# A change to a kernel

A Trainium2 kernel in Tile for eight cores. Each change is traced through the code before it is run; then its result is given, and at the end why.

## The inputs

The reference program's inputs, by name, type and shape, before any split over the cores:

~~~text
x: bfloat16 [16, 192, 64, 64]
L0_conv_ln1_w: bfloat16 [192]
L0_conv_ln1_b: bfloat16 [192]
L0_conv_in_proj_w: bfloat16 [384, 192]
L0_conv_in_proj_b: bfloat16 [384]
L0_conv_dw_k: bfloat16 [192, 1, 3, 3]
L0_conv_le_k: bfloat16 [192, 1, 3, 3]
L0_conv_decay_logits: bfloat16 [4, 192]
L0_conv_mix_logits: bfloat16 [4, 192]
L0_conv_input_scale: bfloat16 [4, 192]
L0_conv_bn_w: bfloat16 [192]
L0_conv_bn_b: bfloat16 [192]
L0_conv_out_proj_w: bfloat16 [192, 192]
L0_conv_out_proj_b: bfloat16 [192]
L0_conv_ln2_w: bfloat16 [192]
L0_conv_ln2_b: bfloat16 [192]
L0_conv_fc1_w: bfloat16 [768, 192]
L0_conv_fc1_b: bfloat16 [768]
L0_conv_fc2_w: bfloat16 [192, 768]
L0_conv_fc2_b: bfloat16 [192]
L1_conv_w1: bfloat16 [48, 192]
L1_conv_gamma: bfloat16 [48]
L1_conv_beta: bfloat16 [48]
L1_conv_running_mean: bfloat16 [48]
L1_conv_running_var: bfloat16 [48]
L1_conv_w2: bfloat16 [1728, 48]
L1_conv_b2: bfloat16 [1728]
L1_conv_bias: bfloat16 [192]
~~~

## The kernel

This version passes the check below. Parts that the changes do not touch are left out, as marked.

~~~python
import numpy as np
import concourse.bass as bass
from concourse import mybir
from concourse.libnrt import PhysicalAddress, get_fabric, logical_to_physical_core_id
BF = mybir.dt.bfloat16
F32 = mybir.dt.float32
AF = mybir.ActivationFunctionType
O = mybir.AluOpType
AX = mybir.AxisListType
C, C2, HID, NPIX = 192, 384, 768, 4096
PRE = "L0_conv_"
def input_shard_spec():
    return {}
def view(ap, off, dims):
    return bass.AP(tensor=ap.tensor, offset=ap.offset + off, ap=[list(ap.ap[0])] + [list(d) for d in dims])
def dram(t, off, dims):
    return bass.AP(tensor=t.tensor if hasattr(t, "tensor") else t, offset=off, ap=[list(d) for d in dims])
def const_table():
    t = np.zeros((128, 176), np.float32)
    t[:, 0:128] = np.eye(128)
    t[:64, 128] = 1
    t[64:, 129] = 1
# ... lines 23 to 36 left out
PERIOD_A1 = """
    ip0:0 sm:3 xna:1 ip1:0 r:3 GT0:0 xnb:1 Pt0:0 bc:2 GT1:0 sb:5 Pt1:0 ip2:0 bs:2 sa:5 ip3:0 GT2:0 st:4
    Pt2:0 Pt3:0 GT3:0
"""
# ... lines 41 to 43 left out
PERIOD = """
    fa0:0 GA1:1 opA0:1 G0:0 fb0:0 x1A0:1 opA1:1 G1:0 X2A1:-1 oC0:-1 x1A1:1 t1:-2 oC1:-1 X2A0:-1 sA0:1
    opC:1 sA1:1 X2C:-1 fa1:0 t2:-2 pl:-1 hb:-1 x1C:1 sC:1 up:-1 tr0:2 G2:0 us:-1 c2:-2 bu:-1 fb1:0
    fc2A0:0 halo:-1 G3:0 stats:1 fc2A1:0 GA0:2 sm:1 fa2:0 c1:-2 rr:1 fc2A2:0 G4:0 fb2:0 gc:-1 gate:-1
    bcA0:1 G5:0 bcC:1 nA0:1 fc2A3:0 nC:1 taps:-1 fc2A4:0 wA:-1 bcA1:1 t0:-1 fc2A5:0 nA1:1 tr1:2 c0:-1
"""
TAPS = ((0, 0), (0, 1), (0, 2), (1, 0))
def mask_of(a, b):
    return get_fabric().get_dma_mask(a.rid, int(a.se_id), b.rid, int(b.se_id))
def kernel(tc, ins, outs):
    nc = tc.nc
    V, S, T, G, SY = nc.vector, nc.scalar, nc.tensor, nc.gpsimd, nc.sync
    out = outs[0][:, :, :, :].rearrange("b c h w -> b c (h w)")
    x = ins["x"][:, :, :, :].rearrange("b c h w -> b c (h w)")
    P = lambda n: ins[PRE + n]
    Q = lambda n: ins["L1_conv_" + n]
    def mm(o, l, r, start=True, stop=True):
        T.matmul(o, l, r, start=start, stop=stop, skip_group_check=True)
    pid = nc.partition_id()
    table = nc.inline_tensor(const_table())
    pools = {}
    def openp(name, kind="sb", **kw):
        c = (tc.sbuf_pool if kind == "sb" else tc.psum_pool)(name=name, bufs=1, reuse_waits="tile", **kw)
        p = c.__enter__()
        pools[name] = c
        return p
    def closep(name):
        pools.pop(name).__exit__(None, None, None)
    def tl(pool, shape, dt, name, bufs=1):
        return pool.tile(shape, dt, name=name, tag=name, bufs=bufs)
    cst = openp("cst")
    pA = openp("pA", side="right")
    cf = tl(cst, [128, 176], F32, "cf")
    G.dma_start(cf[:], table[:])
    cb = tl(cst, [128, 176], BF, "cb")
    V.tensor_copy(cb[:], cf[:])
    ident, identf = cb[:, 0:128], cf[:, 0:128]
    ones_b = cb[:, 168:169]
    Pt = tl(pA, [128, 96, 2, 66], BF, "Pt")
    GT = tl(pA, [128, 8, 3, 32, 2, 8], BF, "GT")
    S1 = [tl(pA, [128, 32 * 198], BF, f"S1_{i}") for i in range(2)]
    S2a = [tl(pA, [128, 2, 16 * 132], BF, f"S2a_{i}") for i in range(2)]
    S2d = [tl(pA, [128, 2, 16 * 128], BF, f"S2d_{i}") for i in range(2)]
    SVs = {}
    G.memset(Pt[:, :, :, 0:1], 0.0)
    G.memset(Pt[:, :, :, 65:66], 0.0)
    D1 = nc.dram_tensor("D1", [64 + C * 198 + 64], BF, kind="Internal")
    D2a = nc.dram_tensor("D2a", [64 + C * 132 + 64], BF, kind="Internal")
    D2d = nc.dram_tensor("D2d", [C * 128 + 64], BF, kind="Internal")
    DV = nc.dram_tensor("DV", [96 * 512], BF, kind="Internal")
    WTA = tl(cst, [128, 2, 2, 96], BF, "WTA")
    WTB = tl(cst, [128, 2, 2, 96], BF, "WTB")
    G.memset(WTB[64:128], 0.0)
    pf = tl(cst, [96, 2, 14], F32, "pf")
    wk = openp("wk", side="right")
    wloads = []
    def ldw(**kw):
        wloads.append(lambda: SY.dma_start(**kw))
    wo_raw = tl(wk, [96, 2, C], BF, "wo_raw")
    ldw(out=wo_raw[:], in_=P("out_proj_w")[:, :].rearrange("(b p) c -> p b c", p=96))
    f2raw = tl(wk, [96, 2, HID], BF, "f2raw")
    ldw(out=f2raw[:], in_=P("fc2_w")[:, :].rearrange("(b p) c -> p b c", p=96))
    f1raw = tl(wk, [128, 6, C], BF, "f1raw")
    ldw(out=f1raw[:], in_=P("fc1_w")[:, :].rearrange("(b p) c -> p b c", p=128))
    lw = tl(wk, [128, C], BF, "lw")
    lb = tl(wk, [128, C], BF, "lb")
    ldw(out=lw[:], in_=dram(P("ln2_w")[:], 0, [[0, 128], [1, C]]))
    ldw(out=lb[:], in_=dram(P("ln2_b")[:], 0, [[0, 128], [1, C]]))
    bi = tl(wk, [6, 128], BF, "bi")
    ldw(out=bi[:], in_=P("fc1_b")[:].rearrange("(b p) -> b p", p=128))
    w1r = tl(wk, [48, 256], BF, "w1r")
    ldw(out=w1r[:, 0:C], in_=Q("w1")[:, :])
    rows = tl(wk, [7, C], BF, "rows")
    for k, v in enumerate((P("out_proj_b"), P("fc2_b"), Q("bias"))):
        ldw(out=rows[k:k + 1], in_=v[:].unsqueeze(0))
    lrow = tl(wk, [4, 48], BF, "lrow")
    for k, n in enumerate(("gamma", "beta", "running_mean", "running_var")):
        ldw(out=lrow[k:k + 1], in_=Q(n)[:].unsqueeze(0))
    w2v = Q("w2")[:, :].rearrange("(c k) r -> c k r", k=9)
    b2v = Q("b2")[:].rearrange("(c k) -> c k", k=9)
    w2r = tl(wk, [128, 2, 4, 48], BF, "w2r")
    b2r = tl(wk, [128, 2, 4], BF, "b2r")
    ldw(out=w2r[:, 0], in_=w2v[0:128, 0:4])
    ldw(out=b2r[:, 0], in_=b2v[0:128, 0:4])
    for i in range(2):
        ldw(out=w2r[64 * i:64 * i + 64, 1], in_=w2v[128:192, 0:4])
        ldw(out=b2r[64 * i:64 * i + 64, 1], in_=b2v[128:192, 0:4])
    xs = openp("xs")
    psA = openp("psA", "ps")
    chunks = [(i, cidx) for i in range(2) for cidx in range(4)]
    xbuf = {}
    def load_x(n):
        i, cidx = chunks[n]
        xa = tl(xs, [128, 1024], BF, "xa", 7)
        xb = tl(xs, [128, 1024], BF, "xb", 7)
        sl = slice(cidx * 1024, cidx * 1024 + 1024)
        SY.dma_start(out=xa[:], in_=x[bass.ds(pid * 2 + i, 1), 0:128, sl].rearrange("o c t -> (o c) t"))
        SY.dma_start(out=xb[:], in_=x[bass.ds(pid * 2 + i, 1), 128:192, sl].to_broadcast([2, 64, 1024]))
        xbuf[n] = (xa, xb)
    load_x(0)
# ... lines 144 to 148 left out
    SY.dma_start(out=prm[8:12], in_=P("input_scale")[:, :])
    SY.dma_start(out=prm[12:13], in_=P("bn_w")[:].unsqueeze(0))
    SY.dma_start(out=prm[13:14], in_=P("bn_b")[:].unsqueeze(0))
    kt = tl(xs, [96, 2, 2, 9], BF, "kt")
    SY.dma_start(out=kt[:, 0], in_=P("dw_k")[:, :, :, :].rearrange("(h j) o a b -> j h (o a b)", j=96))
# ... lines 154 to 156 left out
    for k, n in enumerate(("ln1_w", "ln1_b")):
        S.dma_start(out=ln[:, 0, k:k + 1], in_=P(n)[0:128].unsqueeze(1))
        S.dma_start(out=ln[0:64, 1, k:k + 1], in_=P(n)[128:192].unsqueeze(1))
    brow = tl(xs, [65, C2], BF, "brow")
    S.dma_start(out=brow[64:65], in_=P("in_proj_b")[:].unsqueeze(0))
    for n in range(2, 7):
        load_x(n)
    for f in wloads:
        f()
    def inproj_weights():
# ... lines 167 to 169 left out
        jw = tl(xs, [128, 2], BF, "jw")
        V.tensor_scalar(jw[:, 0:1], lnf[:, 0:1], -1.0 / C, None, O.mult)
        V.tensor_scalar(jw[0:64, 1:2], lnf[0:64, 1:2], -1.0 / C, None, O.mult)
        dA = tl(xs, [128, 128], BF, "dA")
        dB = tl(xs, [64, 64], BF, "dB")
        V.tensor_scalar(dA[:], ident, lnf[:, 0:1], None, O.mult)
        V.tensor_scalar(dB[:], ident[0:64, 0:64], lnf[0:64, 1:2], None, O.mult)
        ra = tl(xs, [128, C2], BF, "ra")
        rb = tl(xs, [64, C2], BF, "rb")
        pa_ = tl(psA, [128, 2, 1024], BF, "bc")
        for b in range(3):
            T.transpose(pa_[:, 0, b * 128:b * 128 + 128], wraw[:, b, 0:128], ident)
        for b in range(3):
            T.transpose(pa_[0:64, 1, b * 128:b * 128 + 128], wraw[:, b, 128:192], ident)
        S.activation(ra[:], pa_[:, 0, 0:C2], AF.Copy, bias=0.0, scale=1.0)
        S.activation(rb[:], pa_[0:64, 1, 0:C2], AF.Copy, bias=0.0, scale=1.0)
        wst.update(dA=dA, dB=dB, jw=jw, ra=ra, rb=rb)
    wst = {}
    def WT_fold():
        dA, dB, jw, ra, rb = (wst[k] for k in ("dA", "dB", "jw", "ra", "rb"))
        po = tl(psA, [128, 4, 256], F32, "ip", 2)
        po = po[:].rearrange("p a b -> p (a b)")
        oA, oB = po[:, 0:C2], po[:, 512:512 + C2]
# ... lines 193 to 201 left out
    def WT_evac():
        oA, oB = wst["oA"], wst["oB"]
        V.tensor_copy(WTA[:], oA.rearrange("p (t h j) -> p h t j", t=2, h=2))
        S.activation(WTB[0:64], oB[0:64].rearrange("p (t h j) -> p h t j", t=2, h=2), AF.Copy, bias=0.0, scale=1.0)
        V.tensor_tensor(WTB[64:65], oB[64:65].rearrange("p (t h j) -> p h t j", t=2, h=2),
                        brow[64:65].rearrange("p (t h j) -> p h t j", t=2, h=2), O.add)
# ... lines 208 to 223 left out
        sm = tl(xs, [96, 2], F32, "sm")
# ... lines 225 to 227 left out
    def decay_tables():
        th, ti, ex, sm = (dk[k] for k in ("th", "ti", "ex", "sm"))
# ... lines 230 to 237 left out
        HV = xs.tile([96, 2, 2, 128], F32, name="HV", tag="HV", bufs=1)
# ... lines 239 to 254 left out
        HB = tl(xs, [96, 2, 128], BF, "HB")
        V.tensor_copy(HB[:], HV[:, 0])
        HW = tl(xs, [96, 128, 2, 2], BF, "HW")
# ... lines 258 to 281 left out
    def load_S1(q):
        k = q % 2
        SY.dma_start(out=S1[k][:], in_=dram(D1[:], 64 + 1 + 32 * q * 198, [[96 * 198, 2], [-1, 64], [1, 32 * 198]]))
    def load_S2(q):
        k = q % 2
        for h in range(2):
            c0 = 96 * h + 32 * q
            SY.dma_start(out=S2a[k][:, h], in_=dram(D2a[:], 64 + 1 + c0 * 132, [[16 * 132, 2], [-1, 64], [1, 16 * 132]]))
            SY.dma_start(out=S2d[k][:, h], in_=dram(D2d[:], 63 + c0 * 128, [[16 * 128, 2], [-1, 64], [1, 16 * 128]]))
    def load_SV(g):
        SVs[g] = tl(pA, [128, 8, 256], BF, "SV", 4)
        SY.dma_start(out=SVs[g][:], in_=dram(DV[:], g * 8 * 512, [[2, 128], [512, 8], [1, 256]]))
# ... lines 294 to 297 left out
    def small_var(st, n, eps, pool):
        t1 = tl(pool, [128, n], F32, "lt1", 2)
        V.tensor_scalar(t1[:], st[:, 0], 1.0 / C, None, O.mult)
        V.tensor_tensor(t1[:], t1[:], t1[:], O.mult)
        V.scalar_tensor_tensor(t1[:], st[:, 1], 1.0 / C, t1[:], O.mult, O.subtract)
        V.tensor_scalar(t1[:], t1[:], 0.0, eps, O.max, O.add)
        return t1
    def small_pow(t1, n, out_bf):
        G.tensor_tensor(out_bf, t1, cf[:, 169:170].to_broadcast([128, n]), O.pow)
    def small_r(st, n, eps, out_bf, pool):
        small_pow(small_var(st, n, eps, pool)[:], n, out_bf)
    def chunk(n):
        ops, t = {}, {}
        i, cidx = chunks[n]
        def op(f):
            ops[f.__name__] = f
            return f
        @op
        def sa():
            t["sa"] = tl(xs, [128, 1024], BF, "sa", 3)
            xa = xbuf[n][0]
            V.tensor_tensor(t["sa"][:], xa[:], xa[:], O.mult)
        @op
        def sb():
            xb = xbuf[n][1]
            V.tensor_tensor(xb[64:128], xb[64:128], xb[64:128], O.mult)
        @op
        def st():
            xa, xb = xbuf[n]
            p = t["st"] = tl(psA, [128, 2, 8], F32, "st")
            first = True
            for k, a in enumerate((xa, t["sa"])):
                for blk in range(8):
                    mm(p[:, k, blk:blk + 1], a[:, blk * 128:blk * 128 + 128], ones_b, start=first)
                    first = False
            for blk in range(8):
                mm(p[:, :, blk], xb[:, blk * 128:blk * 128 + 128], cb[:, 166:168], start=False)
        @op
        def sm():
            t["var"] = small_var(t["st"], 8, 1e-6, xs)
        @op
        def r():
            t["r"] = tl(xs, [128, 8], BF, "r", 3)
            small_pow(t["var"][:], 8, t["r"][:])
        @op
        def bc():
            p = t["bc"] = tl(psA, [128, 1024], F32, "bc")
            for blk in range(8):
                mm(p[:, blk * 128:blk * 128 + 128], t["r"][:, blk:blk + 1].to_broadcast([128, 128]), ident)
        @op
        def bs():
            t["bs"] = tl(xs, [128, 1024], BF, "bs", 2)
            S.activation(t["bs"][:], t["bc"][:], AF.Copy, bias=0.0, scale=1.0)
        @op
        def xna():
            t["xna"] = tl(xs, [128, 1024], BF, "xna", 2)
            V.tensor_tensor(t["xna"][:], xbuf[n][0][:], t["bs"][:], O.mult)
        @op
        def xnb_():
            V.tensor_tensor(xnb[n % 2][0:64, :], xbuf[n][1][0:64, :], t["bs"][0:64, :], O.mult)
        ops["xnb"] = xnb_
        def block(b4):
            h0 = cidx * 16 + b4 * 4
            def ip():
                p = t[f"ip{b4}"] = tl(psA, [128, 4, 256], F32, "ip", 2)
                for rr in range(4):
                    tk = slice((b4 * 4 + rr) * 64, (b4 * 4 + rr) * 64 + 64)
                    for h in range(2):
                        mm(p[64 * h:64 * h + 64, rr, 0:192], t["xna"][:, tk], WTA[:, h].rearrange("p t j -> p (t j)"), start=True, stop=False)
                    for h in range(2):
                        mm(p[64 * h:64 * h + 64, rr, 0:192], xnb[n % 2][:, tk], WTB[:, h].rearrange("p t j -> p (t j)"), start=False)
            def gt():
                S.activation(GT[:, h0 // 8, :, :, i, h0 % 8:h0 % 8 + 4].rearrange("p q j r -> p (q j) r"),
                             t[f"ip{b4}"][:, :, 96:192].rearrange("p r j -> p j r"), AF.Sigmoid, bias=0.0, scale=1.0)
            def pt():
                S.activation(Pt[:, :, i, 1 + h0:5 + h0], t[f"ip{b4}"][:, :, 0:96].rearrange("p r j -> p j r"), AF.Copy, bias=0.0, scale=1.0)
            ops[f"ip{b4}"], ops[f"GT{b4}"], ops[f"Pt{b4}"] = ip, gt, pt
        for b4 in range(4):
            block(b4)
        return ops
    WO = tl(cst, [96, 2, C], BF, "WO")
    F1A = tl(cst, [128, 768], BF, "F1A")
    F1C = tl(cst, [128, 768], BF, "F1C")
    F2 = tl(cst, [128, 6, C], BF, "F2")
    f1b = tl(cst, [128, 6], F32, "f1b")
    W1 = tl(cst, [128, 2, 48], F32, "W1")
    B2f = tl(cst, [128, 2, 4], F32, "B2f")
    vec = tl(cst, [128, 2, 3], F32, "vec")
    W2 = tl(cst, [48, 2, 4, 128], BF, "W2")
    lf = tl(cst, [48, 4], F32, "lf")
    wf = tl(xs, [128, 6, 256], BF, "wf")
    fs = tl(xs, [128, 6], F32, "fs")
    ft = xs.tile([128, 3, C], F32, name="ft", tag="HV", bufs=1)
    def fold_bias(k):
        sl = slice(3 * k, 3 * k + 3)
        V.tensor_tensor(ft[:], f1raw[:, sl], lb[:].unsqueeze(1).to_broadcast([128, 3, C]), O.mult)
        V.tensor_reduce(f1b[:, sl], ft[:], AX.X, O.add)
    def fold_w(k):
        sl = slice(3 * k, 3 * k + 3)
        V.tensor_tensor(ft[:], f1raw[:, sl], lw[:].unsqueeze(1).to_broadcast([128, 3, C]), O.mult)
        V.tensor_reduce(fs[:, sl], ft[:], AX.X, O.add)
        V.tensor_scalar(fs[:, sl], fs[:, sl], 1.0 / C, None, O.mult)
        V.tensor_tensor(wf[:, sl, 0:C], ft[:], fs[:, sl].unsqueeze(2).to_broadcast([128, 3, C]), O.subtract)
        G.tensor_copy(wf[:, sl, 192:256], wf[:, sl, 128:192])
    def w_f1(dst, o):
        t_ = tl(psA, [128, 768], BF, "wpA")
        for b in range(6):
            T.transpose(t_[:, 128 * b:128 * b + 128], wf[:, b, o:o + 128], ident)
        S.activation(dst[:], t_[:], AF.Copy, bias=0.0, scale=1.0)
    def w_f2(m3):
        t_ = tl(psA, [128, 3, C], BF, "wpA")
        for m in range(3):
            for b in range(2):
                o = (m3 * 3 + m) * 128
                T.transpose(t_[:, m, 96 * b:96 * b + 96], f2raw[:, b, o:o + 128], ident[0:96, 0:96])
        S.activation(F2[:, 3 * m3:3 * m3 + 3], t_[:], AF.Copy, bias=0.0, scale=1.0)
    def w_misc():
        t_ = tl(psA, [96, 2, C], BF, "wpA")
        for h in range(2):
            for b in range(2):
                T.transpose(t_[:, h, 96 * b:96 * b + 96], wo_raw[:, b, 96 * h:96 * h + 96], ident[0:96, 0:96])
        S.activation(WO[:], t_[:], AF.Copy, bias=0.0, scale=1.0)
    def w_small():
        G.tensor_copy(w1r[:, 192:256], w1r[:, 128:192])
        t_ = tl(psA, [128, 256], BF, "wpA")
        for h in range(2):
            T.transpose(t_[:, 48 * h:48 * h + 48], w1r[:, 128 * h:128 * h + 128], ident[0:48, 0:48])
        T.transpose(t_[:, 96:102], bi[:], ident[0:6, 0:6])
        T.transpose(t_[:, 112:115], rows[0:3, 0:128], ident[0:3, 0:3])
        for i in range(2):
            T.transpose(t_[64 * i:64 * i + 64, 120:123], rows[0:3, 128:192], ident[0:3, 0:3])
        T.transpose(t_[0:48, 128:132], lrow[:], ident[0:4, 0:4])
        V.tensor_copy(W1[:], t_[:, 0:96].rearrange("p (a b) -> p a b", a=2))
        V.tensor_tensor(f1b[:], f1b[:], t_[:, 96:102], O.add)
        V.tensor_copy(vec[:], t_[:, 112:128].rearrange("p (a b) -> p a b", a=2)[:, :, 0:3])
        V.tensor_copy(lf[:], t_[0:48, 128:132])
        V.tensor_copy(B2f[:], b2r[:])
        V.tensor_scalar(lf[:, 3:4], lf[:, 3:4], 1e-5, None, O.add)
        G.tensor_tensor(lf[:, 3:4], lf[:, 3:4], cf[0:48, 169:170], O.pow)
        V.tensor_tensor(lf[:, 0:1], lf[:, 0:1], lf[:, 3:4], O.mult)
        V.tensor_tensor(lf[:, 2:3], lf[:, 2:3], lf[:, 0:1], O.mult)
        V.tensor_tensor(lf[:, 1:2], lf[:, 1:2], lf[:, 2:3], O.subtract)
        V.tensor_scalar(lf[:, 0:1], lf[:, 0:1], 1.0 / NPIX, None, O.mult)
    def w_w2():
        for h in range(2):
            t_ = tl(psA, [48, 4, 128], BF, "wpA")
            for k in range(4):
                T.transpose(t_[:, k], w2r[:, h, k], ident)
            V.tensor_copy(W2[:, h], t_[:])
    wpieces = [lambda: fold_bias(0), lambda: fold_bias(1), lambda: fold_w(0), lambda: fold_w(1),
               lambda: w_f1(F1A, 0), lambda: w_f1(F1C, 128), lambda: w_f2(0), lambda: w_f2(1), w_misc, w_small, w_w2]
    order = tc.manual_schedule(engines={mybir.EngineType.PE, mybir.EngineType.Activation, mybir.EngineType.DVE})
    order.__enter__()
    cks = [chunk(n) for n in range(8)]
    def run(*names):
        for w in names:
            k, n = w.split(":")
            cks[int(n)].pop(k)()
    run("sb:0", "sa:0")
    inproj_weights()
    run("st:0", "sm:0", "r:0")
    WT_fold()
    run("sb:1", "sa:1")
    WT_evac()
    run("bc:0", "bs:0", "st:1", "sm:1", "r:1")
    decay_acts()
    run("xna:0", "xnb:0", "sb:2", "sa:2", "st:2", "sm:2", "r:2", "bc:1", "bs:1")
    warm0 = tl(xs, [4, 4], F32, "warm0")
    S.activation(warm0[:], cf[0:4, 0:4], AF.Sigmoid, bias=0.0, scale=1.0)
    run("sb:3", "sa:3", "st:3", "sb:4", "sa:4")
    period = [(k, int(o)) for k, o in (w.split(":") for w in PERIOD_A1.split())]
    for n in range(8):
        for k, o in period:
            if n + o < 8 and k in cks[n + o]:
                cks[n + o].pop(k)()
        if n == 0:
            load_x(7)
            decay_tables()
            load_S1(0)
            load_S2(0)
            for g in range(4):
                load_SV(g)
        if n == 1:
            load_S1(1)
            load_S2(1)
        if n >= 1:
            for _ in range(2):
                if wpieces:
                    wpieces.pop(0)()
    closep("psA")
    closep("xs")
    rx = openp("rx")
    RX = tl(rx, [128, 8, 3, 512], BF, "RX")
    GS = tl(rx, [96, 8, 4], F32, "GS")
    UG = tl(rx, [48, 8, 8, 2], F32, "UG")
    HR = tl(rx, [128, 8, 192], BF, "HR")
    land = nc.dram_tensor("land", [8, 7, 128, 1536], BF, kind="Internal")
    G.memset(HR[:], 0.0)
    with tc.collective(replica_groups=[list(range(8))], shared_outs=[RX[:], GS[:], UG[:], HR[:], land[:]], sems=3 + 1 + 26) as cc:
        sem_a, sem_g, sem_u, sem_h, sem_f = cc.sems[0:3], cc.sems[3], cc.sems[4:12], cc.sems[12:20], cc.sems[20:30]
        a2 = openp("a2")
        ps2 = openp("ps2", "ps")
        tmps = [tl(a2, [128, 2, 4, 2, 66], BF, f"tmp{i}") for i in range(3)]
        for t in tmps:
            G.memset(t[:, :, :, :, 0:1], 0.0)
            G.memset(t[:, :, :, :, 65:66], 0.0)
        Rst = tl(a2, [128, 3, 16], F32, "Rst")
        c1s, c2s, tvs, trs = {}, {}, {}, {}
        def conv1(g):
            q, g4 = divmod(g, 4)
            k = q % 2
            c1 = tl(ps2, [128, 2, 4, 2, 64], F32, "c1")
            for s in range(4):
                for dh in range(3):
                    for half in range(2):
                        for par in range(2):
                            jq = 16 * par + 4 * g4 + s
                            o = (jq * 3 + dh) * 66
                            hs = slice(64 * half, 64 * half + 64)
                            mm(c1[64 * par:64 * par + 64, half, s], S1[k][hs, o:o + 64],
                               Pt[hs, 32 * q + jq, :, dh:dh + 64], start=(s == 0 and dh == 0), stop=(dh == 2))
            c1s[g] = c1
        def ev1(g):
            S.activation(tmps[g % 3][:, :, :, :, 1:65].rearrange("p a s i h -> p (a s i) h"),
                         c1s.pop(g)[:].rearrange("p a s i h -> p (a s i) h"), AF.Copy, bias=0.0, scale=1.0)
        def ev2(g):
            tr_ = trs[g] = tl(a2, [128, 8, 128], BF, "tr", 2)
            G.tensor_copy(tr_[:].rearrange("p a (h i) -> p a h i", i=2), view(tmps[g % 3][:], 130, [[132, 8], [-1, 64], [-66, 2]]))
        def trans(g):
            tp = tl(ps2, [128, 8, 128], BF, "tp")
            for k in range(8):
                T.transpose(tp[:, k], trs[g][:, k], ident)
            tvs[g] = tp
        def tv(g):
            t_ = tl(a2, [128, 8, 128], BF, "tv", 2)
            V.tensor_copy(t_[:], tvs[g][:])
            tvs[g] = t_
        def vert(g):
            t_, c2, sv = tvs.pop(g), c2s[g], SVs.pop(g)
            for s in range(4):
                for par in range(2):
                    for half in range(2):
                        mm(view(c2[64 * half:64 * half + 64, par, s], 0, [[1, 64], [64, 2]]), t_[:, 4 * half + s, 64 * par:64 * par + 64],
                           view(sv[:], (par * 4 + s) * 256 + half, [[4, 64], [2, 2]]), start=False, stop=True)
        def conv2(g):
# ... lines 543 to 546 left out
            for s in range(4):
                jl = 4 * g4 + s
                for dh in range(3):
                    for par in range(2):
                        for half in range(2):
                            pr = slice(64 * par, 64 * par + 64)
                            if dh == 1:
                                w = S2d[k][pr, half, jl * 128:jl * 128 + 64]
# ... lines 555 to 559 left out
        def mixed(g):
            q, g4 = divmod(g, 4)
            c2 = c2s.pop(g)
            for par in range(2):
                j0 = 16 * par + 4 * g4
                gv = GT[:, :, q, j0:j0 + 4].rearrange("p k s i e -> p (s i) k e")
                V.tensor_tensor(gv, c2[:, par].rearrange("p s i (k e) -> p (s i) k e", k=8), gv, O.mult)
            gv = GT[:, :, q].rearrange("p k (a j) i e -> p a k (j i e)", a=2)[:, :, :, 64 * g4:64 * g4 + 64]
            return gv
        def square(gv):
            sq = tl(a2, [128, 2, 8, 64], BF, "sq", 3)
            S.activation(sq[:], gv, AF.Square, bias=0.0, scale=1.0)
            return gv, sq
        def bnstat(g, gv, sq):
            q, g4 = divmod(g, 4)
            sp = tl(ps2, [128, 512], F32, "sp")
            for t in range(4):
                stt, par = divmod(t, 2)
                mm(sp[32 * t:32 * t + 32, :], cb[:, 128:160], gv[:, par] if stt == 0 else sq[:, par])
            V.tensor_reduce(Rst[:, q, 4 * g4:4 * g4 + 4], sp[:].rearrange("p (k s e) -> p s k e", k=8, s=4), AX.XY, O.add)
        sqd = {}
        def group(g):
            def sq():
                sqd[g] = square(sqd[g])
            def mx():
                sqd[g] = mixed(g)
            def bn():
                bnstat(g, *sqd.pop(g))
            return dict(conv1=lambda: conv1(g), ev1=lambda: ev1(g), ev2=lambda: ev2(g), trans=lambda: trans(g), tv=lambda: tv(g),
                        conv2=lambda: conv2(g), vert=lambda: vert(g), mixed=mx, sq=sq, bn=bn)
        groups = [group(g) for g in range(12)]
        period = [(k, int(o)) for k, o in (w.split(":") for w in PERIOD_A2.split())]
# ... lines 592 to 598 left out
                if k == "vert" and g + 4 < 12:
                    load_SV(g + 4)
                if k == "conv1" and g == 3:
                    load_S1(2)
                if k == "conv2" and g == 3:
                    load_S2(2)
                if k == "mixed" and g % 4 == 3:
                    q = g // 4
                    cc.remote_dma_broadcast_einops(RX[:, :, q], GT[:, :, q].rearrange("p k j i e -> p k (j i e)"),
                                                   remote_sem=sem_a[q], rearrange="R p S f -> S p R f")
        R2 = tl(a2, [128, 3, 2, 16], F32, "R2")
        for par in range(2):
            V.tensor_scalar(R2[:, :, par], Rst[:], cf[:, 164 + par:165 + par], None, O.mult)
        bp = tl(ps2, [96, 4], F32, "sp")
        mm(bp[:], R2[:].rearrange("p q a j -> p (q a j)"), cf[:, 160:164])
        bs = tl(rx, [96, 4], F32, "bs")
        V.tensor_copy(bs[:], bp[:])
        cc.remote_dma_broadcast_einops(GS[:], bs[:], remote_sem=sem_g, repeat="R p f -> S p R f")
        warm = tl(rx, [4, 4], F32, "warm")
        S.activation(warm[:], cf[0:4, 0:4], AF.Gelu, bias=0.0, scale=1.0)
        bna = tl(rx, [96, 2], F32, "bna")
        bnb = tl(rx, [96, 2], F32, "bnb")
        closep("ps2")
        closep("a2")
        closep("wk")
        closep("pA")
        def bn_coefficients():
            cc.wait_inc(sem_g, 16, acquire=[GS[:]])
            me = tl(rx, [96, 4], F32, "me")
            V.tensor_reduce(me[:], GS[:].rearrange("p r j -> p j r"), AX.X, O.add)
            V.tensor_scalar(me[:], me[:], 1.0 / 65536, None, O.mult)
            va = tl(rx, [96, 2], F32, "va")
            V.tensor_tensor(va[:], me[:, 0:2], me[:, 0:2], O.mult)
            V.tensor_tensor(va[:], me[:, 2:4], va[:], O.subtract)
            V.tensor_scalar(va[:], va[:], 0.0, 1e-5, O.max, O.add)
            G.tensor_tensor(va[:], va[:], cf[0:96, 169:170].to_broadcast([96, 2]), O.pow)
            V.tensor_tensor(bna[:], va[:], pf[:, :, 12], O.mult)
            V.tensor_tensor(bnb[:], me[:, 0:2], bna[:], O.mult)
            V.tensor_tensor(bnb[:], pf[:, :, 13], bnb[:], O.subtract)
        pb = openp("pb")
        psB = openp("psB", "ps")
        for q in range(3):
            cc.wait_inc(sem_a[q], 16, acquire=[RX[:, :, q]])
        X2A = [tl(pb, [128, 2, 9, 66], BF, f"X2A{i}") for i in range(2)]
        X2C = [tl(pb, [128, 9, 66], BF, f"X2C{i}") for i in range(2)]
        for t in X2A:
            G.memset(t[:, :, :, 0:1], 0.0)
            G.memset(t[:, :, :, 65:66], 0.0)
        for t in X2C:
            G.memset(t[:, :, 0:1], 0.0)
            G.memset(t[:, :, 65:66], 0.0)
        xbs = {}
        OTs = {}
        def xload(r):
            xA = tl(pb, [128, 2, 512], BF, f"xA{r}")
            xC = tl(pb, [128, 512], BF, f"xC{r}")
            ts_ = bass.ds(pid * 512, 512)
            SY.dma_start(out=xA[:], in_=x[2 * r:2 * r + 2, 0:128, ts_].rearrange("i c t -> c i t"))
            for i in range(2):
                SY.dma_start(out=xC[64 * i:64 * i + 64], in_=x[2 * r + i, 128:192, ts_])
            xbs[r] = (xA, xC)
        def superstep(r):
            ops, tiles = {}, {}
            XA, XC = X2A[r % 2], X2C[r % 2]
            xA, xC = xbs[r]
            def op(f):
                ops[f.__name__] = f
                return f
            def sb(name, shape, dt=BF, bufs=2):
                if name not in tiles:
                    tiles[name] = tl(pb, shape, dt, name, bufs)
                return tiles[name]
            def ps(name, shape, dt=F32, tag="fr", bufs=2):
                tiles[name] = tl(psB, shape, dt, tag, bufs)
                return tiles[name]
            get = tiles.__getitem__
            hw = lambda a: a.rearrange("p (h w) -> p h w", h=8)
            def image(i):
                def tr():
                    tp = ps(f"tp{i}", [96, 8, 128], BF)
                    for h in range(8):
                        for q in range(3):
                            T.transpose(tp[32 * q:32 * q + 32, h], view(RX[:, r, q], i * 8 + h, [[16, 32]]), ident)
                def GA():
                    tp = get(f"tp{i}")
                    ga = sb(f"GA{i}", [96, 2, 512], BF, 3)
                    for half in range(2):
                        S.activation(hw(ga[:, half]), tp[:, :, 64 * half:64 * half + 64],
                                     AF.Gelu, bias=bnb[:, half:half + 1], scale=bna[:, half:half + 1])
                def opA():
                    po = ps(f"po{i}", [128, 512])
                    for half in range(2):
                        mm(po[:], WO[:, half, 0:128], get(f"GA{i}")[:, half], start=half == 0, stop=half == 1)
                def x1A():
                    V.scalar_tensor_tensor(sb(f"x1A{i}", [128, 512], BF, 3)[:], get(f"po{i}")[:], vec[:, 0, 0:1], xA[:, i], O.add, O.add)
                def sA():
                    S.activation(sb(f"sA{i}", [128, 512])[:], get(f"x1A{i}")[:], AF.Square, bias=0.0, scale=1.0)
                def bcA():
                    bA = ps(f"bA{i}", [128, 512])
                    for b in range(4):
                        mm(bA[:, 128 * b:128 * b + 128], get(f"rr{i}")[:, b:b + 1].to_broadcast([128, 128]), ident)
                def nA():
                    V.tensor_tensor(sb(f"nA{i}", [128, 512])[:], get(f"x1A{i}")[:], get(f"bA{i}")[:], O.mult)
                def X2A_():
                    V.scalar_tensor_tensor(XA[:, i, 1:9, 1:65], hw(get("oA")[:, i]), vec[:, 0, 1:2], hw(get(f"x1A{i}")[:]), O.add, O.add,
                                           accum_out=sb("pl", [128, 5], F32)[:, i:i + 1])
                for n, f in dict(tr=tr, GA=GA, opA=opA, x1A=x1A, sA=sA, bcA=bcA, nA=nA, X2A=X2A_).items():
# ... lines 706 to 709 left out
            def opC():
                pc = ps("pc", [128, 512])
                for half in range(2):
                    for i in range(2):
                        mm(pc[64 * i:64 * i + 64], WO[:, half, 128:192], get(f"GA{i}")[:, half], start=half == 0, stop=half == 1)
            @op
            def x1C():
                V.scalar_tensor_tensor(sb("x1C", [128, 512], BF, 3)[:], get("pc")[:], vec[:, 1, 0:1], xC[:], O.add, O.add)
            @op
            def sC():
                V.tensor_tensor(sb("sC", [128, 512])[:], get("x1C")[:], get("x1C")[:], O.mult)
            @op
            def stats():
                st = ps("st", [128, 2, 2, 4])
                first = True
                for i in range(2):
                    for k, a in enumerate((get(f"x1A{i}"), get(f"sA{i}"))):
                        for b in range(4):
                            mm(st[:, k, i, b:b + 1], a[:, 128 * b:128 * b + 128], ones_b, start=first)
                            first = False
                for k, c in enumerate((get("x1C"), get("sC"))):
                    for b in range(4):
                        mm(st[:, k, :, b], c[:, 128 * b:128 * b + 128], cb[:, 166:168], start=False)
            @op
            def sm():
                tiles["var"] = small_var(get("st")[:].rearrange("p k i b -> p k (i b)"), 8, 1e-6, pb)
            @op
            def rr():
                for i in range(2):
                    small_pow(get("var")[:, 4 * i:4 * i + 4], 4, sb(f"rr{i}", [128, 4])[:])
            @op
            def bcC():
                bC = ps("bC", [128, 512])
                for b in range(4):
                    for i in range(2):
                        mm(bC[64 * i:64 * i + 64, 128 * b:128 * b + 128], get(f"rr{i}")[:, b:b + 1].to_broadcast([128, 64]), ident)
            @op
            def nC():
                V.tensor_tensor(sb("nC", [128, 512])[:], get("x1C")[:], get("bC")[:], O.mult)
            def pair(p):
                m0, m1 = 2 * p, 2 * p + 1
                def fa():
                    h0 = ps(f"h{m0}", [128, 2, 512], F32, "hp")
                    h1 = ps(f"h{m1}", [128, 2, 512], F32, "hp")
                    for i in range(2):
                        mm(h0[:, i], F1A[:, 128 * m0:128 * m0 + 128], get(f"nA{i}")[:], start=True, stop=False)
                    for m, h, st in ((m0, h0, False), (m1, h1, True)):
                        for i in range(2):
                            sl = slice(64 * i, 64 * i + 64)
                            mm(h[:, i], F1C[sl, 128 * m:128 * m + 128], get("nC")[sl], start=st, stop=not st)
                def fb():
                    for i in range(2):
                        mm(get(f"h{m1}")[:, i], F1A[:, 128 * m1:128 * m1 + 128], get(f"nA{i}")[:], start=False, stop=True)
# ... lines 763 to 765 left out
            def slab(m):
                def act():
                    S.activation(sb("H", [128, 6, 2, 512])[:, m], get(f"h{m}")[:], AF.Gelu, bias=f1b[:, m:m + 1], scale=1.0)
                def fc2A():
                    oA = ps("oA", [128, 2, 512], F32, "A", 1) if m == 0 else get("oA")
                    for i in range(2):
                        mm(oA[:, i], F2[:, m, 0:128], get("H")[:, m, i], start=m == 0, stop=m == 5)
                ops[f"G{m}"], ops[f"fc2A{m}"] = act, fc2A
            for m in range(6):
                slab(m)
            def oC(h):
                o = ps("oC", [128, 512]) if h == 0 else get("oC")
                for m in range(3 * h, 3 * h + 3):
                    for i in range(2):
                        mm(o[64 * i:64 * i + 64], F2[:, m, 128:192], get("H")[:, m, i], start=m == 0, stop=m == 5)
            ops["oC0"], ops["oC1"] = lambda: oC(0), lambda: oC(1)
            def X2C_():
                V.scalar_tensor_tensor(XC[:, 1:9, 1:65], hw(get("oC")[:]), vec[:, 1, 1:2], hw(get("x1C")[:]), O.add, O.add,
                                       accum_out=sb("pl", [128, 5], F32)[:, 2:3])
            ops["X2C"] = X2C_
            @op
            def pl():
                V.tensor_scalar(get("pl")[:, 3:5], cf[:, 166:168], get("pl")[:, 2:3], None, O.mult)
            @op
            def up():
                u = ps("up", [48, 2])
                mm(u[:], W1[:, 0], get("pl")[:, 0:2], start=True, stop=False)
                mm(u[:], W1[:, 1], get("pl")[:, 3:5], start=False, stop=True)
            @op
            def us():
                V.tensor_copy(sb("us", [48, 2], F32)[:], get("up")[:])
            @op
            def bu():
                cc.remote_dma_broadcast_einops(UG[:, r], get("us")[:], remote_sem=sem_u[r], repeat="R p f -> S p R f")
            @op
            def hb():
                h = sb("hb", [128, 3, 64])
                G.tensor_copy(h[:, 0:2], XA[:, :, 8, 1:65])
                G.tensor_copy(h[:, 2], XC[:, 8, 1:65])
            @op
            def halo():
                comm(None, r, get("hb"))
            @op
            def gc():
                G.tensor_copy(XA[:, :, 0, 1:65], HR[:, r, 0:128].rearrange("p (i w) -> p i w", i=2))
                G.tensor_copy(XC[:, 0, 1:65], HR[:, r, 128:192])
            @op
            def gate():
                tf, tt = sb("tf", [48, 2], F32), sb("tt", [48, 2])
                cc.wait_inc(sem_u[r], 16, acquire=[UG[:, r]])
                V.tensor_reduce(tf[:], UG[:, r].rearrange("p k i -> p i k"), AX.X, O.add)
                V.tensor_scalar(tf[:], tf[:], lf[:, 0:1], lf[:, 1:2], O.mult, O.add)
                V.tensor_scalar(tt[:], tf[:], 0.0, None, O.max)
            @op
            def taps():
                wp = ps("wp", [128, 2, 4, 2])
                for h in range(2):
                    for k in range(4):
                        mm(wp[:, h, k], W2[:, h, k], get("tt")[:])
            @op
            def wA():
                a, c, wp = sb("wA", [128, 4, 2], F32), sb("wC", [128, 4], F32), get("wp")
                V.tensor_tensor(a[:], wp[:, 0], B2f[:, 0].unsqueeze(2).to_broadcast([128, 4, 2]), O.add)
                for i in range(2):
                    sl = slice(64 * i, 64 * i + 64)
                    V.tensor_tensor(c[sl], wp[sl, 1, :, i], B2f[sl, 1], O.add)
            def operands(o):
                if o < 2:
                    return XA[:, o], get("wA")[:, :, o], vec[:, 0, 2:3]
                return XC[:], get("wC")[:], vec[:, 1, 2:3]
            done = []
            def conv(o):
                def first():
                    X, wv, b = operands(o)
                    S.activation(hw(sb(f"ac{o}", [128, 512], F32)[:]), X[:, 0:8, 0:64], AF.Identity, bias=b, scale=wv[:, 0:1])
                def rest():
                    X, wv, b = operands(o)
                    a, ot = hw(get(f"ac{o}")[:]), sb(f"OT{o}", [128, 512])
                    for k in (1, 2, 3):
                        dh, dw = TAPS[k]
                        V.scalar_tensor_tensor(a if k < 3 else hw(ot[:]), X[:, dh:dh + 8, dw:dw + 64], wv[:, k:k + 1], a, O.mult, O.add)
                    done.append(o)
                    if len(done) == 3:
                        OTs[r] = [get(f"OT{j}") for j in range(3)]
                        comm(r, None, None)
                if r < 7:
                    ops[f"t{o}"], ops[f"c{o}"] = first, rest
# ... lines 853 to 855 left out
            def conv_pe():
                for o in range(3):
                    X, wv, b = operands(o)
                    dg = sb(f"dg{o}", [128, 4, 128], BF, 1)
                    for k in range(4):
                        V.tensor_scalar(dg[:, k], ident, wv[:, k:k + 1], None, O.mult)
                    cp = ps("cp", [128, 512])
                    for k, (dh, dw) in enumerate(TAPS):
                        mm(cp[:], dg[:, k], X[:, dh:dh + 8, dw:dw + 64], start=k == 0, stop=k == 3)
                    S.activation(sb(f"OT{o}", [128, 512])[:], cp[:], AF.Identity, bias=b, scale=1.0)
                OTs[r] = [get(f"OT{j}") for j in range(3)]
                comm(r, None, None)
            return ops
        pending = []
        def store(send, sem, pa, images, os=(0, 1, 2)):
            OT = OTs[send]
            if sem is not None:
                cc.wait_inc(sem, len(os) * sum(bin(mask_of(pa[k], pa[0])).count("1") for k in range(1, 8)),
                            acquire=[land[send, :, :, 512 * os[0]:512 * os[-1] + 512]])
# ... lines 875 to 884 left out
        def comm(send, halo, hb):
            parts = [] if send is None else [(0, 1, 2)] if send < 7 else [(0,), (1,), (2,)]
            late = send is not None and send >= 5
            todo = []
            if halo is not None:
                todo = list(pending)
                pending.clear()
            elif not late:
                pending.append(send)
            for arm in tc.SwitchCoreId([mybir.EngineType.Pool, mybir.EngineType.SP], n=128):
                r = arm.logical % 8
                base = arm.logical - r
                pa = [PhysicalAddress.from_phys(logical_to_physical_core_id(base + k)) for k in range(8)]
                if halo is not None and r < 7:
                    m = mask_of(pa[r], pa[r + 1])
                    cc.remote_dma(HR[:, halo], hb[:].rearrange("p a w -> p (a w)"), remote_sem=sem_h[halo],
                                  pid=pa[r + 1].pnc, routing_id=pa[r + 1].rid, dma_engine_mask=m)
                if r > 0:
                    for n, os in enumerate(parts):
                        m = mask_of(pa[r], pa[0])
                        for o in os:
                            cc.remote_dma(land[send, r - 1, :, 512 * o:512 * o + 512], OTs[send][o][:], remote_sem=sem_f[send + n],
                                          pid=pa[0].pnc, routing_id=pa[0].rid, dma_engine_mask=m)
                else:
                    for k in todo:
                        edge = OTs[k][1][0:1, 0:2]
                        G.tensor_copy(edge, edge)
                        store(k, None, pa, (1,))
                    for n, os in enumerate(parts):
                        store(send, sem_f[send + n], pa, (0, 1) if late else (0,), os)
                if halo is not None and r > 0:
                    cc.wait_inc(sem_h[halo], bin(mask_of(pa[r - 1], pa[r])).count("1"), acquire=[HR[:, halo]])
        for r in range(8):
            xload(r)
        steps = [superstep(r) for r in range(8)]
        steps[0].pop("tr0")()
        steps[0].pop("tr1")()
        bn_coefficients()
        period = [(n, int(o)) for n, o in (w.split(":") for w in PERIOD.split())]
        offs = [o for _, o in period]
        for r in range(-max(offs), 8 - min(offs)):
            for n, o in period:
                if 0 <= r + o < 8 and n in steps[r + o]:
                    steps[r + o][n]()
        steps[7]["conv_pe"]()
        order.__exit__(None, None, None)
        closep("psB")
        closep("pb")
    closep("rx")
    closep("cst")
~~~

## The check

Each version is built for the chip and then run in the instruction-level simulator with its race detector on. The run must end, and the outputs must be finite and agree with the reference within bounds. A version can fail by a data race, a semaphore race, a deadlock, NaN or inf, wrong values, a read of memory that it has not written, or a refusal by the build. The simulator fills memory that was never written with NaN and refuses most reads of bytes that still belong to an earlier tile. Tile gives a tile its slot at its first write; tiles of one tag take their slots in the order in which the code first writes them, while other ready work may be reordered; a deadlock over slots is found when the kernel is built.

## Change 1, to the kernel above

~~~diff
--- before.py
+++ after.py
@@ -72,6 +72,7 @@
     def tl(pool, shape, dt, name, bufs=1):
         return pool.tile(shape, dt, name=name, tag=name, bufs=bufs)
     cst = openp("cst")
+    wk = openp("wk", side="right")
     pA = openp("pA", side="right")
     cf = tl(cst, [128, 176], F32, "cf")
     G.dma_start(cf[:], table[:])
@@ -95,7 +96,6 @@
     WTB = tl(cst, [128, 2, 2, 96], BF, "WTB")
     G.memset(WTB[64:128], 0.0)
     pf = tl(cst, [96, 2, 14], F32, "pf")
-    wk = openp("wk", side="right")
     wloads = []
     def ldw(**kw):
         wloads.append(lambda: SY.dma_start(**kw))
@@ -385,67 +385,6 @@
     vec = tl(cst, [128, 2, 3], F32, "vec")
     W2 = tl(cst, [48, 2, 4, 128], BF, "W2")
     lf = tl(cst, [48, 4], F32, "lf")
-    wf = tl(xs, [128, 6, 256], BF, "wf")
-    fs = tl(xs, [128, 6], F32, "fs")
-    ft = xs.tile([128, 3, C], F32, name="ft", tag="HV", bufs=1)
-    def fold_bias(k):
-        sl = slice(3 * k, 3 * k + 3)
-        V.tensor_tensor(ft[:], f1raw[:, sl], lb[:].unsqueeze(1).to_broadcast([128, 3, C]), O.mult)
-        V.tensor_reduce(f1b[:, sl], ft[:], AX.X, O.add)
-    def fold_w(k):
-        sl = slice(3 * k, 3 * k + 3)
-        V.tensor_tensor(ft[:], f1raw[:, sl], lw[:].unsqueeze(1).to_broadcast([128, 3, C]), O.mult)
-        V.tensor_reduce(fs[:, sl], ft[:], AX.X, O.add)
-        V.tensor_scalar(fs[:, sl], fs[:, sl], 1.0 / C, None, O.mult)
-        V.tensor_tensor(wf[:, sl, 0:C], ft[:], fs[:, sl].unsqueeze(2).to_broadcast([128, 3, C]), O.subtract)
-        G.tensor_copy(wf[:, sl, 192:256], wf[:, sl, 128:192])
-    def w_f1(dst, o):
-        t_ = tl(psA, [128, 768], BF, "wpA")
-        for b in range(6):
-            T.transpose(t_[:, 128 * b:128 * b + 128], wf[:, b, o:o + 128], ident)
-        S.activation(dst[:], t_[:], AF.Copy, bias=0.0, scale=1.0)
-    def w_f2(m3):
-        t_ = tl(psA, [128, 3, C], BF, "wpA")
-        for m in range(3):
-            for b in range(2):
-                o = (m3 * 3 + m) * 128
-                T.transpose(t_[:, m, 96 * b:96 * b + 96], f2raw[:, b, o:o + 128], ident[0:96, 0:96])
-        S.activation(F2[:, 3 * m3:3 * m3 + 3], t_[:], AF.Copy, bias=0.0, scale=1.0)
-    def w_misc():
-        t_ = tl(psA, [96, 2, C], BF, "wpA")
-        for h in range(2):
-            for b in range(2):
-                T.transpose(t_[:, h, 96 * b:96 * b + 96], wo_raw[:, b, 96 * h:96 * h + 96], ident[0:96, 0:96])
-        S.activation(WO[:], t_[:], AF.Copy, bias=0.0, scale=1.0)
-    def w_small():
-        G.tensor_copy(w1r[:, 192:256], w1r[:, 128:192])
-        t_ = tl(psA, [128, 256], BF, "wpA")
-        for h in range(2):
-            T.transpose(t_[:, 48 * h:48 * h + 48], w1r[:, 128 * h:128 * h + 128], ident[0:48, 0:48])
-        T.transpose(t_[:, 96:102], bi[:], ident[0:6, 0:6])
-        T.transpose(t_[:, 112:115], rows[0:3, 0:128], ident[0:3, 0:3])
-        for i in range(2):
-            T.transpose(t_[64 * i:64 * i + 64, 120:123], rows[0:3, 128:192], ident[0:3, 0:3])
-        T.transpose(t_[0:48, 128:132], lrow[:], ident[0:4, 0:4])
-        V.tensor_copy(W1[:], t_[:, 0:96].rearrange("p (a b) -> p a b", a=2))
-        V.tensor_tensor(f1b[:], f1b[:], t_[:, 96:102], O.add)
-        V.tensor_copy(vec[:], t_[:, 112:128].rearrange("p (a b) -> p a b", a=2)[:, :, 0:3])
-        V.tensor_copy(lf[:], t_[0:48, 128:132])
-        V.tensor_copy(B2f[:], b2r[:])
-        V.tensor_scalar(lf[:, 3:4], lf[:, 3:4], 1e-5, None, O.add)
-        G.tensor_tensor(lf[:, 3:4], lf[:, 3:4], cf[0:48, 169:170], O.pow)
-        V.tensor_tensor(lf[:, 0:1], lf[:, 0:1], lf[:, 3:4], O.mult)
-        V.tensor_tensor(lf[:, 2:3], lf[:, 2:3], lf[:, 0:1], O.mult)
-        V.tensor_tensor(lf[:, 1:2], lf[:, 1:2], lf[:, 2:3], O.subtract)
-        V.tensor_scalar(lf[:, 0:1], lf[:, 0:1], 1.0 / NPIX, None, O.mult)
-    def w_w2():
-        for h in range(2):
-            t_ = tl(psA, [48, 4, 128], BF, "wpA")
-            for k in range(4):
-                T.transpose(t_[:, k], w2r[:, h, k], ident)
-            V.tensor_copy(W2[:, h], t_[:])
-    wpieces = [lambda: fold_bias(0), lambda: fold_bias(1), lambda: fold_w(0), lambda: fold_w(1),
-               lambda: w_f1(F1A, 0), lambda: w_f1(F1C, 128), lambda: w_f2(0), lambda: w_f2(1), w_misc, w_small, w_w2]
     order = tc.manual_schedule(engines={mybir.EngineType.PE, mybir.EngineType.Activation, mybir.EngineType.DVE})
     order.__enter__()
     cks = [chunk(n) for n in range(8)]
@@ -480,10 +419,6 @@
         if n == 1:
             load_S1(1)
             load_S2(1)
-        if n >= 1:
-            for _ in range(2):
-                if wpieces:
-                    wpieces.pop(0)()
     closep("psA")
     closep("xs")
     rx = openp("rx")
@@ -620,7 +555,6 @@
         bnb = tl(rx, [96, 2], F32, "bnb")
         closep("ps2")
         closep("a2")
-        closep("wk")
         closep("pA")
         def bn_coefficients():
             cc.wait_inc(sem_g, 16, acquire=[GS[:]])
@@ -647,6 +581,67 @@
         for t in X2C:
             G.memset(t[:, :, 0:1], 0.0)
             G.memset(t[:, :, 65:66], 0.0)
+        wf = tl(pb, [128, 6, 256], BF, "wf")
+        fs = tl(pb, [128, 6], F32, "fs")
+        ft = tl(pb, [128, 3, C], F32, "ft")
+        def fold_bias(k):
+            sl = slice(3 * k, 3 * k + 3)
+            V.tensor_tensor(ft[:], f1raw[:, sl], lb[:].unsqueeze(1).to_broadcast([128, 3, C]), O.mult)
+            V.tensor_reduce(f1b[:, sl], ft[:], AX.X, O.add)
+        def fold_w(k):
+            sl = slice(3 * k, 3 * k + 3)
+            V.tensor_tensor(ft[:], f1raw[:, sl], lw[:].unsqueeze(1).to_broadcast([128, 3, C]), O.mult)
+            V.tensor_reduce(fs[:, sl], ft[:], AX.X, O.add)
+            V.tensor_scalar(fs[:, sl], fs[:, sl], 1.0 / C, None, O.mult)
+            V.tensor_tensor(wf[:, sl, 0:C], ft[:], fs[:, sl].unsqueeze(2).to_broadcast([128, 3, C]), O.subtract)
+            G.tensor_copy(wf[:, sl, 192:256], wf[:, sl, 128:192])
+        def w_f1(dst, o):
+            t_ = tl(psB, [128, 768], BF, "hp", 2)
+            for b in range(6):
+                T.transpose(t_[:, 128 * b:128 * b + 128], wf[:, b, o:o + 128], ident)
+            S.activation(dst[:], t_[:], AF.Copy, bias=0.0, scale=1.0)
+        def w_f2(m3):
+            t_ = tl(psB, [128, 3, C], BF, "hp", 2)
+            for m in range(3):
+                for b in range(2):
+                    o = (m3 * 3 + m) * 128
+                    T.transpose(t_[:, m, 96 * b:96 * b + 96], f2raw[:, b, o:o + 128], ident[0:96, 0:96])
+            S.activation(F2[:, 3 * m3:3 * m3 + 3], t_[:], AF.Copy, bias=0.0, scale=1.0)
+        def w_misc():
+            t_ = tl(psB, [96, 2, C], BF, "hp", 2)
+            for h in range(2):
+                for b in range(2):
+                    T.transpose(t_[:, h, 96 * b:96 * b + 96], wo_raw[:, b, 96 * h:96 * h + 96], ident[0:96, 0:96])
+            S.activation(WO[:], t_[:], AF.Copy, bias=0.0, scale=1.0)
+        def w_vec():
+            t_ = tl(psB, [128, 16], BF, "hp", 2)
+            T.transpose(t_[:, 0:3], rows[0:3, 0:128], ident[0:3, 0:3])
+            for i in range(2):
+                T.transpose(t_[64 * i:64 * i + 64, 8:11], rows[0:3, 128:192], ident[0:3, 0:3])
+            V.tensor_copy(vec[:], t_[:].rearrange("p (a b) -> p a b", a=2)[:, :, 0:3])
+        def w_small():
+            G.tensor_copy(w1r[:, 192:256], w1r[:, 128:192])
+            t_ = tl(psB, [128, 256], BF, "hp", 2)
+            for h in range(2):
+                T.transpose(t_[:, 48 * h:48 * h + 48], w1r[:, 128 * h:128 * h + 128], ident[0:48, 0:48])
+            T.transpose(t_[:, 96:102], bi[:], ident[0:6, 0:6])
+            T.transpose(t_[0:48, 128:132], lrow[:], ident[0:4, 0:4])
+            V.tensor_copy(W1[:], t_[:, 0:96].rearrange("p (a b) -> p a b", a=2))
+            V.tensor_tensor(f1b[:], f1b[:], t_[:, 96:102], O.add)
+            V.tensor_copy(lf[:], t_[0:48, 128:132])
+            V.tensor_copy(B2f[:], b2r[:])
+            V.tensor_scalar(lf[:, 3:4], lf[:, 3:4], 1e-5, None, O.add)
+            G.tensor_tensor(lf[:, 3:4], lf[:, 3:4], cf[0:48, 169:170], O.pow)
+            V.tensor_tensor(lf[:, 0:1], lf[:, 0:1], lf[:, 3:4], O.mult)
+            V.tensor_tensor(lf[:, 2:3], lf[:, 2:3], lf[:, 0:1], O.mult)
+            V.tensor_tensor(lf[:, 1:2], lf[:, 1:2], lf[:, 2:3], O.subtract)
+            V.tensor_scalar(lf[:, 0:1], lf[:, 0:1], 1.0 / NPIX, None, O.mult)
+        def w_w2():
+            for h in range(2):
+                t_ = tl(psB, [48, 4, 128], BF, "hp", 2)
+                for k in range(4):
+                    T.transpose(t_[:, k], w2r[:, h, k], ident)
+                V.tensor_copy(W2[:, h], t_[:])
         xbs = {}
         OTs = {}
         def xload(r):
@@ -919,16 +914,27 @@
         steps = [superstep(r) for r in range(8)]
         steps[0].pop("tr0")()
         steps[0].pop("tr1")()
+        w_misc()
+        w_vec()
+        fold_w(0)
+        w_f2(0)
+        w_f2(1)
         bn_coefficients()
+        fold_w(1)
+        late = [lambda: fold_bias(0), lambda: fold_bias(1), w_small, w_w2, lambda: w_f1(F1A, 0), lambda: w_f1(F1C, 128)]
         period = [(n, int(o)) for n, o in (w.split(":") for w in PERIOD.split())]
         offs = [o for _, o in period]
         for r in range(-max(offs), 8 - min(offs)):
             for n, o in period:
                 if 0 <= r + o < 8 and n in steps[r + o]:
                     steps[r + o][n]()
+                    if (n, r + o) == ("sm", 0):
+                        for f in late:
+                            f()
         steps[7]["conv_pe"]()
         order.__exit__(None, None, None)
         closep("psB")
         closep("pb")
+        closep("wk")
     closep("rx")
     closep("cst")
~~~

### Trace

1. The diff, hunk by hunk.
 - `wk` (right side) now opens before `pA` instead of after `pf`.
 - The weight functions and `wf`, `fs`, `ft` leave phase A. `ft` had shared tag `HV`, and the functions used PSUM tag `wpA`.
 - The `wpieces` drain in the chunk loop goes.
 - `closep("wk")` moves from before `closep("pA")` to after `closep("pb")`.
 - The functions return in phase B with SBUF tiles in `pb` and PSUM tiles in `psB` tag `hp`, 2 slots. A new `w_vec` takes the `rows` transposes out of `w_small`.
 - Calls: five pieces before `bn_coefficients()`, `fold_w(1)` after it, and six more in list `late` after `sm` of step 0.

2. Pool nesting. On the right side the order is open `wk`, open `pA`, close `pA`, close `wk`. That is last-in first-out. On the left `cst`, `rx`, `a2`, `pb` nest as before. Can `pA` still grow while another pool shares its side? `load_SV` makes `SV` tiles in `pA` after both right pools are open, and `cst` gains `WO` after `xs` opens, so tile creation after a later open already occurs in both sides' stacks. The nesting holds.

3. Space in phase B, bytes per partition. `wk`: 768 + 3072 + 2304 + 768 + 256 + 512 + 384 + 96 + 768 + 16, near 9 KiB. The new `pb` tiles add 3072 + 24 + 2304. The old `pb`: X2A/X2C 7128, xA/xC 24576, GA 12288, x1A 6144, sA 4096, nA 4096, x1C/sC/nC 7168, H 24576, ac 12288, OT 6144, dg 3072, hb 768, near 112 KB with small tiles beside. `rx` is near 28 KB and the printed `cst` tiles near 12 KB, with `xnb` in left-out lines. The sum is near 170 KB against the roughly 208 KiB that the Trainium skill's SBUF page calls usable. During `a2` the residents are the same as before, and phase A shrinks. The margin is wide.

4. PSUM. `fr` is 2 slots of one bank; `hp` is `[128, 2, 512]` F32, two banks, 2 slots; `A` is two banks, 1 slot: 2 + 4 + 2 = 8. The new `hp` tiles are at most `[128, 768]` BF, 1536 bytes, so the tag's slot size stays. Each transpose output lies in one bank. No bank is added.

5. Slot order on `hp`. Program order of first writes: `w_misc`, `w_vec`, `w_f2(0)`, `w_f2(1)`, `w_small`, `w_w2` twice, `w_f1` twice, then the `fa` tiles. Third tile `w_f2(0)` waits for the ACT copy of `w_misc` or the DVE copy in `w_vec`, whichever frees its slot first; both need only earlier PE work. The fourth waits for the next slot to come free. `w_small` waits for the ACT copy of `w_f2(0)`. Could the late pieces fall between `h0` and its reader? `sm` of step 0 is the entry `sm:1` at r = -1; the first `fa0:0` runs at r = 0. No step's `hp` tile is live then. In the middle, `w_w2`'s second tile needs `w_small`'s or its predecessor's evacuation, all already emitted. The last pieces, the two `w_f1`, need `wf` and DVE evacuations before them. No cycle appears.

6. `fr` slots. `tr0` and `tr1` of step 0 hold both slots until `GA0` at r = -2 and `GA1` at r = -1. The pieces inserted use only `hp`, so `po0` still follows `GA0`. At r = -1 `tr0:2`, `stats:1`, `GA0:2`, `sm:1` are emitted before `late`. ACT therefore meets step 1's `GA0` before the `w_f1` copies, and its `tp0` is already on PE. No `fr` tile live when `late` is emitted waits for a late piece.

7. First readers of each produced tile.
 - `WO`: first read by `opA0:1` at r = -1; written by `w_misc` before the loop.
 - `vec` column 0: first read by `x1A0:1`; written by `w_vec`.
 - `F2`: `fc2A0:0`, r = 0; both `w_f2` earlier.
 - `F1A`, `F1C`: `fa0:0`, r = 0; `late` at r = -1.
 - `f1b`: `G0:0`; `fold_bias(0)` and `(1)` write both halves and `w_small` then adds the transposed bias, in that order in `late`.
 - `W1`, `lf`, `B2f`, `W2`: `up`, `gate`, `wA`, `taps` of step 0 come at r = 1, offset -1.
 None of these reads is emitted before its writer.

8. Inside the functions. `fold_w(0)` fills `wf[:, 0:3]`, `fold_w(1)` fills `wf[:, 3:6]`, each with the Pool copy into 192:256, before `w_f1(F1C, 128)` reads 128:256. `ft` is reused by both folds and both biases; these are DVE operations, with Tile's access tracking ordering the reuse. `w_f1` reads `wf` on PE after both DVE and Pool writers.

9. Does `w_vec` read an unwritten PSUM element? It writes columns 0:3 on 128 partitions, then 8:11 on partitions 0-63 and 64-127. The read is `rearrange("p (a b)", a=2)[:, :, 0:3]`, columns 0..2 and 8..10. The Trainium skill's PSUM page says that a 2-byte transpose writes pairs and an odd count zeroes the half-word after; those are columns 3 and 11, which nobody reads. Start columns 0 and 8 are word-aligned. `w_small` keeps 0:96, 96:102, 128:132, and reads just those: 48 + 48, six, and four on partitions 0-47. All covered.

10. Operand rules. DVE additions with PSUM have one PSUM input: `f1b[:]` with `t_[:, 96:102]`. Pool touches `w1r`, `wf`, `lf` and `cf`, all SBUF. All two-input DVE operations here start at partition 0. Identity and input of each transpose are both BF.

11. Could Pool deadlock now that `lf`'s `O.pow` runs in the collective? Pool blocks at `comm` waits on `sem_h`, and Pool and SP are outside the manual schedule. The first `comm`, `halo` of step 0, needs `hb`, hence `X2A` of step 0, which is placed on DVE behind `w_small`'s own multiply that needs the pow. So the pow cannot land behind that comm. The `w1r` copy and `wf` copies feed F1 and `f1b`, which also precede `X2A`. That closes it.

12. Waits and lifetimes. The removed blocks contain no semaphore operation. `sem_g` is still waited in `bn_coefficients` before `GA0`. The `wk` loads are issued through `wloads` before their readers, and `wk` is not closed until after `order.__exit__` and `closep("pb")`, so its tiles stay valid for `late`. In phase B the tiles of `pb` cannot overlay `wk`.

13. Names. `late` in `comm` is a local assignment, distinct from the list. The loop variable `f` and `n` are rebound in kernel scope, but the nested functions carry their own. `wf`, `fs`, `ft` are bound before the calls. Left-out lines in `inproj_weights`, `decay_tables`, `pair` and others cannot be checked for uses of the moved tiles.

14. Forecast: no fault found in the printed lines. The riskiest new access is the `hp` tag shared between setup transposes and `fa`, together with `F1A` being written late; `if (n, r + o) == ("sm", 0):` fires at r = -1, before `fa0:0`, and closes it. The version is expected to pass.

Verdict before the run: it passes the check (chance of passing: 86 in 100).

### Result

The version passed the check.

## Why change 1 passed

A near version read memory that it had not written, or went out of bounds:

~~~text
concourse.bass_interp.WorkerFailure: Worker process crashed during simulation: 1 (exit code 1), 2 (exit code 1), 3 (exit code 1), 4 (exit code 1), 5 (exit code 1), 7 (exit code 1), 8 (exit code 1)
Worker 1 raised RuntimeError: Attempt to read data for sbuf tensor vec_225 (id: 58) accessed memory that's uninitialized
(The other workers' errors are in this exception's `raised`, and on stderr.)
~~~

From that version to this one:

~~~diff
--- before.py
+++ after.py
@@ -614,4 +614,10 @@
                     T.transpose(t_[:, h, 96 * b:96 * b + 96], wo_raw[:, b, 96 * h:96 * h + 96], ident[0:96, 0:96])
             S.activation(WO[:], t_[:], AF.Copy, bias=0.0, scale=1.0)
+        def w_vec():
+            t_ = tl(psB, [128, 16], BF, "hp", 2)
+            T.transpose(t_[:, 0:3], rows[0:3, 0:128], ident[0:3, 0:3])
+            for i in range(2):
+                T.transpose(t_[64 * i:64 * i + 64, 8:11], rows[0:3, 128:192], ident[0:3, 0:3])
+            V.tensor_copy(vec[:], t_[:].rearrange("p (a b) -> p a b", a=2)[:, :, 0:3])
         def w_small():
             G.tensor_copy(w1r[:, 192:256], w1r[:, 128:192])
@@ -620,11 +626,7 @@
                 T.transpose(t_[:, 48 * h:48 * h + 48], w1r[:, 128 * h:128 * h + 128], ident[0:48, 0:48])
             T.transpose(t_[:, 96:102], bi[:], ident[0:6, 0:6])
-            T.transpose(t_[:, 112:115], rows[0:3, 0:128], ident[0:3, 0:3])
-            for i in range(2):
-                T.transpose(t_[64 * i:64 * i + 64, 120:123], rows[0:3, 128:192], ident[0:3, 0:3])
             T.transpose(t_[0:48, 128:132], lrow[:], ident[0:4, 0:4])
             V.tensor_copy(W1[:], t_[:, 0:96].rearrange("p (a b) -> p a b", a=2))
             V.tensor_tensor(f1b[:], f1b[:], t_[:, 96:102], O.add)
-            V.tensor_copy(vec[:], t_[:, 112:128].rearrange("p (a b) -> p a b", a=2)[:, :, 0:3])
             V.tensor_copy(lf[:], t_[0:48, 128:132])
             V.tensor_copy(B2f[:], b2r[:])
@@ -914,4 +916,5 @@
         steps[0].pop("tr1")()
         w_misc()
+        w_vec()
         fold_w(0)
         w_f2(0)
@@ -919,7 +922,5 @@
         bn_coefficients()
         fold_w(1)
-        fold_bias(0)
-        fold_bias(1)
-        late = [w_small, w_w2, lambda: w_f1(F1A, 0), lambda: w_f1(F1C, 128)]
+        late = [lambda: fold_bias(0), lambda: fold_bias(1), w_small, w_w2, lambda: w_f1(F1A, 0), lambda: w_f1(F1C, 128)]
         period = [(n, int(o)) for n, o in (w.split(":") for w in PERIOD.split())]
         offs = [o for _, o in period]
~~~

The easiest place to break was `vec`. `x1A0` adds `vec[:, 0, 0:1]`, and the period has `x1A0:1` ahead of `sm:1`. Step 0 therefore reads `vec` at r = -1 before `if (n, r + o) == ("sm", 0):` releases the `late` pieces. DVE is under `tc.manual_schedule`, and the write must also stand earlier in the code for the read to depend on it.

Here the call `w_vec()`, made after `w_misc()` and before the loop, writes `vec` from its own PSUM tile.

The near version filled `vec` inside `w_small`, which runs from `late`. Its message, "sbuf tensor vec_225 (id: 58) accessed memory that's uninitialized", names that tile. The reader is likely `x1A0` of step 0, since the message gives no instruction. The rule comes from the check: a version can fail by a read of memory that it has not written.

The other late products are read later: `F1A`, `F1C` and `f1b` from r = 0, and `W1`, `lf`, `B2f`, `W2` from r = 1. `WO` and `F2` are written before the loop. The `hp` slots are free for the setup tiles, because `fa0:0` first runs at r = 0. `closep("wk")` follows `closep("pb")`, so the raw weights outlive their readers. The simulator pass does not settle the chip, which was not run.

The trace in hindsight. Step 7 decided it: `vec` "written by `w_vec`" before `x1A0:1`. Step 14 ranked the shared `hp` tag and late `F1A` above that read, though the near version failed on `vec`.

Step 11 has two false statements. "Pool blocks at `comm` waits on `sem_h`": a default `cc.wait_inc` itself executes nothing and holds no engine; later accesses to `HR[:, halo]` wait. "The `w1r` copy and `wf` copies feed F1 and `f1b`": the `w1r` copy feeds `W1`, the `wf` copies feed `F1C`, and `f1b` comes from `f1raw`, `lb` and `bi`. Neither changes the outcome.

The result settles the space and slot doubts of steps 3, 5 and 6 for this build. Step 13 left the unprinted lines open.

To carry over. When setup work is moved into a software-pipelined loop, find each produced tile's first reader by its period entry and offset, and check that the writer is emitted before it, per tile and not per helper function.
